# A change to a kernel

A Trainium2 kernel in raw Bass. Each change is traced through the code before it is run; then its result is given, and at the end why.

## The inputs

From the reference program:

~~~python
kernel_name = 'mk_decoder_postln_d2_seqx_r8_086ed8'
~~~

The reference program's inputs, by name, type and shape:

~~~text
x: float32 [32, 56, 128]
ctx_1024: float32 [32, 1500, 128]
L0_attn_wq: float32 [128, 128]
L0_attn_bq: float32 [128]
L0_attn_wk: float32 [128, 128]
L0_attn_bk: float32 [128]
L0_attn_wv: float32 [128, 128]
L0_attn_bv: float32 [128]
L0_attn_wo: float32 [128, 128]
L0_attn_bo: float32 [128]
L0_xattn_Wk: float32 [128, 128]
L0_xattn_Wv: float32 [128, 128]
L0_xattn_bv: float32 [128]
L0_xattn_Wq: float32 [128, 128]
L0_xattn_bq: float32 [128]
L0_xattn_Wo: float32 [128, 128]
L0_xattn_bo: float32 [128]
L0_ffn_w_up: float32 [8, 512, 128]
L0_ffn_w_down: float32 [8, 128, 512]
L0_ffn_b_up: float32 [8, 512]
L0_ffn_b_down: float32 [8, 128]
L0_ffn_w_router: float32 [8, 128]
L1_attn_ln_g: float32 [128]
L1_attn_ln_b: float32 [128]
L1_attn_mix_w: float32 [128, 1, 3]
L1_attn_mix_b: float32 [128]
L1_attn_Wi: float32 [128, 128]
L1_attn_bi: float32 [128]
L1_attn_Wsin: float32 [128, 32]
L1_attn_bsin: float32 [32]
L1_attn_Wd: float32 [128, 32]
L1_attn_bd: float32 [32]
L1_attn_Wsel: float32 [128, 32]
L1_attn_bsel: float32 [32]
L1_attn_Wso: float32 [32, 128]
L1_attn_bso: float32 [128]
L1_attn_Wg: float32 [128, 128]
L1_attn_bg: float32 [128]
L1_attn_Wout: float32 [128, 128]
L1_attn_bout: float32 [128]
L1_xattn_ln_gamma: float32 [128]
L1_xattn_ln_beta: float32 [128]
L1_xattn_w_q: float32 [128, 1024]
L1_xattn_w_kv: float32 [128, 2048]
L1_xattn_w_out: float32 [1024, 128]
L1_xattn_b_out: float32 [128]
L1_xattn_gate: float32 [1]
L1_ffn_shared_gate: float32 [256, 128]
L1_ffn_shared_up: float32 [256, 128]
L1_ffn_shared_down: float32 [128, 256]
L1_ffn_gate_w: float32 [8, 128, 256]
L1_ffn_up_w: float32 [8, 128, 256]
L1_ffn_down_w: float32 [8, 256, 128]
L1_ffn_router_w: float32 [8, 128]
L1_ffn_routing_bias: float32 [8]
~~~

## The kernel

This version passes the check below. Parts that the changes do not touch are left out, as marked.

~~~python
from contextlib import ExitStack
import numpy as np
import concourse.bass as bass
from concourse import mybir
fp32 = mybir.dt.float32
fp32r = mybir.dt.float32r
u32 = mybir.dt.uint32
fp16 = mybir.dt.float16
ALU = mybir.AluOpType
ACT = mybir.ActivationFunctionType
AX = mybir.AxisListType
B, S, D = 32, 56, 128
SP = 64
PAIRS = B // 2
# ... lines 15 to 17 left out
CT = CB * S
C, KT, KP = 1500, 12, 125
CP = KT * 128
H0, DH0, WIN = 16, 8, 32
H1, DH1 = 16, 64
E, U0, I1 = 8, 512, 256
EPS = 1e-5
NEG = -1.0e30
def this(i, n=1, per=1):
    return i * per + (per + n)
def last(i, n=1, per=1):
    return i * per + n
# ... lines 30 to 33 left out
    def sb(self, ctx, name, shape, dt=fp32):
        return ctx.enter_context(self.nc.sbuf_tensor(name, shape, dt))
    def sem(self, ctx, name):
        handle = ctx.enter_context(self.nc.semaphore(name))
        self.used.append(handle.num)
        return handle
# ... lines 40 to 57 left out
        psum = ctx.enter_context(nc.psum_tensor("setup_psum", [128, 8, 512], fp32))
# ... lines 59 to 131 left out
def open_sems(engine, per, *sems):
    for s in sems:
        engine.sem_inc(s, per)
class Tail:
    def __init__(self, k, ctx, tag, inner=None, router=None, final=False, per=None):
        sem = lambda name: k.sem(ctx, f"{tag}_{name}")
# ... lines 138 to 145 left out
        self.r_ready = sem("r_ready")
# ... lines 147 to 154 left out
        self.feat_stored = sem("feat_stored")
# ... lines 156 to 171 left out
            self.logits_kept = sem("logits_kept")
# ... lines 173 to 246 left out
    def tensor_transpose(self, pe, i, p, bank):
        pe.wait_ge(self.out_ready, this(i, p + 1, self.per))
        pe.transpose(bank, self.out[:, p, :], self.k.ident[:, :]).then_inc(self.xnT_ready, 1)
    def scalar_store(self, act, i, p, bank):
        k = self.k
        act.wait_ge(self.xnT_ready, this(i, p + 1, self.per))
        if self.router is not None:
            act.wait_ge(self.logits_ready, last(i, self.per, self.per) if p == 0 else this(i, p, self.per))
            k.nc.scalar.activation(self.xnT[:, :], bank, ACT.Copy).then_inc(self.xnT_kept, 1)
        src = bank.rearrange("p (b s) -> p b s", b=2)[:, :, 0:S]
        dst = k.x_feat[:, bass.ds(2 * (i * self.per + p), 2), :]
        if self.inner:
            gain, bias = self.inner
            k.nc.scalar.activation(dst, src, ACT.Identity, bias=bias, scale=gain)\
                .then_inc(self.feat_stored, 1)
        else:
            k.nc.scalar.activation(dst, src, ACT.Copy).then_inc(self.feat_stored, 1)
    def tensor_logits(self, pe, i, p, bank):
        pe.wait_ge(self.xnT_kept, this(i, p + 1, self.per))
        pe.matmul(bank, self.xnT[:, :], self.router[:, :], start=True, stop=True).then_inc(self.logits_ready, 1)
    def vector_logits(self, dve, i, p, bank):
        dve.wait_ge(self.logits_ready, this(i, p + 1, self.per))
        self.k.nc.vector.tensor_copy(self.k.logits[:, bass.ds(i * self.per + p, 1), :],
                                     bank.unsqueeze(1)).then_inc(self.logits_kept, 1)
# ... lines 271 to 294 left out
def self_attention_phase(k):
    nc = k.nc
    HP = H0 // 2
    steps = PairSteps(project=0, scores=1, transpose=2, attend=3, output=4, norm=5)
    PER, pair, n = steps.PER, steps.pair, steps.count
    with ExitStack() as ctx:
        t = Tail(k, ctx, "sa", per=PER)
        sem = lambda name: k.sem(ctx, "sa_" + name)
# ... lines 303 to 313 left out
        prT = k.sb(ctx, "sa_prT", [2 * S, PER, HP, 128])
        on = k.sb(ctx, "sa_on", [128, PER, D])
        oT = k.sb(ctx, "sa_oT", [128, PER, 128])
        psum = ctx.enter_context(nc.psum_tensor("sa_psum", [128, 8, 512], fp32))
        late_weights_loaded = sem("late_weights_loaded")
        qs_zeroed, kq_ready, v_ready = sem("qs_zeroed"), sem("kq_ready"), sem("v_ready")
        q_kept, k_kept, v_kept, xdup_ready = sem("q_kept"), sem("k_kept"), sem("v_kept"), sem("xdup_ready")
# ... lines 321 to 337 left out
        def _(pool):
            open_sems(pool, PER, xbo_ready, keys_ready)
            t.open_pool(pool)
            def step(i, s):
# ... lines 342 to 345 left out
                if at:
# ... lines 347 to 349 left out
                    for half in range(2):
                        done = pool.tensor_tensor(kexp[:, p, half, :, :],
# ... lines 352 to 365 left out
        def _(pe):
# ... lines 367 to 369 left out
            def step(i, s):
# ... lines 371 to 378 left out
                if at:
# ... lines 380 to 383 left out
                    for half in range(2):
                        for hh in range(2):
                            done = nc.tensor.matmul(psum[half * SP:(half + 1) * SP, hh, 0:8 * S], qs[:, p, half, :],
# ... lines 387 to 395 left out
                if at:
# ... lines 397 to 399 left out
                    for hp in range(HP):
                        done = nc.tensor.transpose(psum[0:2 * S, 4 + hp // 4, (hp % 4) * 128:(hp % 4 + 1) * 128],
# ... lines 402 to 405 left out
                    for half in range(2):
                        done = nc.tensor.matmul(psum[0:2 * S, 2, half * D:(half + 1) * D],
# ... lines 408 to 422 left out
                if at:
# ... lines 424 to 427 left out
                    for half in range(2):
                        for hp in range(HP):
                            done = nc.tensor.matmul(psum[half * SP:(half + 1) * SP, 6, hp * 16:(hp + 1) * 16],
# ... lines 431 to 491 left out
        def _(act):
# ... lines 493 to 495 left out
            def step(i, s):
                at = pair(i, s, "project")
                if at:
# ... lines 499 to 504 left out
                    nc.scalar.activation(qs[:, p, :, 0:S], psum[:, 3, 2 * S:4 * S].rearrange("p (b s) -> p b s", b=2),
                                         ACT.Identity, bias=k.bq0_scaled[:, :], scale=DH0 ** -0.5).then_inc(q_kept, 1)
# ... lines 507 to 514 left out
                if at:
                    j, p = at
                    act.wait_ge(v_ready, last(j, p + 1, PER))
                    nc.scalar.activation(xdup[:, p, :, :, :], k.x_feat[:, bass.ds(2 * (j * PER + p), 2), :]
                                         .unsqueeze(2).to_broadcast([128, 2, 2, S]), ACT.Copy).then_inc(xdup_ready, 1)
                at = pair(i, s, "transpose")
                if at:
# ... lines 522 to 524 left out
                    nc.scalar.activation(prT[:, p, :, :].rearrange("p (a h) s -> p a (h s)", a=2),
                                         psum[0:2 * S, 4:6, :], ACT.Copy).then_inc(prT_kept, 1)
# ... lines 527 to 537 left out
def context_attention_phase(k):
# ... lines 539 to 542 left out
    with ExitStack() as ctx:
        t = Tail(k, ctx, "ca", router=k.router0, per=PER)
        sem = lambda name: k.sem(ctx, "ca_" + name)
# ... lines 546 to 549 left out
        prT = k.sb(ctx, "ca_prT", [128, 2, KT, 128])
# ... lines 551 to 556 left out
        psum = ctx.enter_context(nc.psum_tensor("ca_psum", [128, 8, 512], fp32))
# ... lines 558 to 588 left out
        def _(pool):
            open_sems(pool, PER, xb_ready)
            t.open_pool(pool)
            def step(i, s):
# ... lines 593 to 596 left out
                if at:
                    j, p = at
                    pool.wait_ge(t.r_ready, last(j, p + 1, PER))
# ... lines 600 to 606 left out
        def _(pe):
# ... lines 608 to 611 left out
            def transposes(j, p, r):
                for c in range(4):
                    kt = 4 * r + c
                    done = nc.tensor.transpose(psum[:, 4 + r % 2, c * 128:(c + 1) * 128],
                                               pr[:, p, kt * 128:(kt + 1) * 128], k.ident[:, :])
                done.then_inc(prT_ready, 1)
            def values(p, part):
                for kt in range(part * KT // 2, (part + 1) * KT // 2):
                    for half in range(2):
                        done = nc.tensor.matmul(psum[half * SP:(half + 1) * SP, 6, 0:D],
                                                prT[:, p, kt, half * SP:(half + 1) * SP],
                                                ctxN[:, p, half, kt * D:(kt + 1) * D],
                                                start=(kt == 0), stop=(kt == KT - 1))
                return done
            def step(i, s):
                at = pair(i, s, "project")
                if at:
                    j, p = at
                    pe.wait_ge(qk_kept, n(i, s, 1))
                    pe.wait_ge(t.r_ready, n(i, s, 5))
                    pe.wait_ge(t.logits_kept, n(i, s, 6))
# ... lines 633 to 635 left out
                if at:
# ... lines 637 to 640 left out
                    for c in range(4):
                        for half in range(2):
                            done = nc.tensor.matmul(psum[half * SP:(half + 1) * SP, c, 0:Q4], qk[:, p, half, :],
                                                    ctxT[:, p, half, c * Q4:(c + 1) * Q4], start=True, stop=True)
                    done.then_inc(scores_ready, 1)
                at = pair(i, s, "output")
                if at:
# ... lines 648 to 650 left out
                    pe.wait_ge(t.logits_kept, n(i, s, 6))
# ... lines 652 to 675 left out
                if at:
# ... lines 677 to 679 left out
                    pe.wait_ge(t.feat_stored, n(i, s, 5))
# ... lines 681 to 683 left out
                if at:
                    values(at[1], 1).then_inc(pv_ready, 1)
                at = pair(i, s, "output")
                if at:
# ... lines 688 to 690 left out
                    pe.wait_ge(t.feat_stored, n(i, s, 5))
# ... lines 692 to 699 left out
                if at:
                    pe.wait_ge(t.feat_stored, n(i, s, 5))
                    pe.wait_ge(t.r_ready, n(i, s, 4))
# ... lines 703 to 706 left out
        def _(dve):
# ... lines 708 to 712 left out
            def step(i, s):
# ... lines 714 to 737 left out
                if at:
# ... lines 739 to 741 left out
                    nc.vector.scalar_tensor_tensor(t.r[:, p, :], psum[:, 7, 128:256], rinv[:, p, :], xb[:, p, :],
                                                   ALU.mult, ALU.add).then_inc(t.r_ready, 1)
                    t.vector_moments(dve, j, p)
                at = pair(i, s, "transpose")
                if at:
                    j, p = at
                    dve.wait_ge(t.r_ready, last(j, p + 1, PER))
# ... lines 749 to 766 left out
            dve.wait_ge(top_ready, last(PAIRS // PER, PER, PER))
# ... lines 768 to 770 left out
        def _(act):
# ... lines 772 to 774 left out
            def step(i, s):
                at = pair(i, s, "output")
                if at:
# ... lines 778 to 780 left out
                    nc.scalar.activation(oT[:, p, :], psum[:, 7, 0:128], ACT.Copy).then_inc(oT_kept, 1)
                at = pair(i, s, "transpose")
                if at:
# ... lines 784 to 786 left out
                    nc.scalar.activation(prT[:, p, 4:8, :].rearrange("p a b -> p (a b)"), psum[:, 5, :],
                                         ACT.Copy).then_inc(odd_kept, 1)
# ... lines 789 to 800 left out
                if at:
# ... lines 802 to 804 left out
                    nc.scalar.activation(qk[:, p, :, 0:S], psum[:, 7, 0:2 * S].rearrange("p (b s) -> p b s", b=2),
                                         ACT.Copy).then_inc(qk_kept, 1)
                at = pair(i, s, "values")
                if at:
# ... lines 809 to 811 left out
                    nc.scalar.activation(o_tok[:, p, :], psum[:, 6, 0:128], ACT.Copy).then_inc(o_kept, 1)
            steps.run(act, step)
def routing_phase(k, layer):
    nc = k.nc
    with ExitStack() as ctx:
        sem = lambda name: k.sem(ctx, f"route{layer}_{name}")
        sb = lambda name, shape, dt=fp32: k.sb(ctx, f"route{layer}_{name}", shape, dt)
# ... lines 819 to 823 left out
        first = sb("first", [128, PAIRS, E])
# ... lines 825 to 828 left out
        psum = ctx.enter_context(nc.psum_tensor(f"route{layer}_psum", [128, 8, 512], fp32))
# ... lines 830 to 868 left out
        def _(dve):
# ... lines 870 to 875 left out
            values = k.logits
            if layer == 1:
# ... lines 878 to 881 left out
                values = first
# ... lines 883 to 916 left out
        def _(pe):
            for g in range(FOLDS):
# ... lines 919 to 921 left out
                for j in range(4):
                    h = 4 * (g % (FOLDS // 2)) + j
                    rows, h = slice(h // 8 * DH1, (h // 8 + 1) * DH1), h % 8
                    done = nc.tensor.matmul(psum[:, g, j * D:(j + 1) * D], a[rows, h, :], b[rows, h, :], start=True, stop=True)
                done.then_inc(fold_ready, 1)
        @block.scalar
        def _(act):
            if layer == 1:
                act.wait_ge(biased_ready, 1)
                nc.scalar.activation(first[:, :, :], biased[:, :, :], ACT.Sigmoid).then_inc(exp_ready, 1)
# ... lines 932 to 934 left out
            for name, (source, high, low) in k.parts.items():
                split_ready(act, name)
                for e in range(NE):
                    nc.scalar.activation(high[:, e], source[:, e], ACT.Copy).then_inc(high_kept[name], 1)
# ... lines 939 to 944 left out
def expert_phase(k, layer):
# ... lines 946 to 949 left out
    with ExitStack() as ctx:
# ... lines 951 to 954 left out
        sem = lambda name: k.sem(ctx, f"{tag}_{name}")
        sb = lambda name, shape, dt=fp32: k.sb(ctx, f"{tag}_{name}", shape, dt)
# ... lines 957 to 963 left out
        part = sb("part", [128, 2, CT])
        acc = sb("acc", [128, CB, S])
        mixed = sb("mixed", [128, CB, SP])
        psum = ctx.enter_context(nc.psum_tensor(f"{tag}_psum", [128, 8, 512], fp32))
# ... lines 968 to 985 left out
        def slot(i, e):
# ... lines 987 to 1037 left out
        def _(pe):
# ... lines 1039 to 1048 left out
            def chunk(i, tail, first=False, end=False):
                x = (x_hi[:, :], x_lo[:, :])
                def spread_weights(e):
                    if e >= 2:
                        pe.wait_ge(spread_kept, this(i, e - 1, E))
                    if not first:
                        if 0 <= e - 3 < CK:
                            pe.wait_ge(t.r_ready, last(i, e - 2, CK))
                    for p in range(CK):
                        done = nc.tensor.transpose(psum[:, 6 + e % 2, p * 128:(p + 1) * 128],
                                                   wc[:, p, e:e + 1].to_broadcast([128, 128]), k.ident[:, :])
                    done.then_inc(spread_ready, 1)
# ... lines 1061 to 1072 left out
                def project(e):
                    pe.wait_ge(part_ready, slot(i, e))
                    if not first and not final and 0 <= e - 3:
                        pe.wait_ge(t.feat_stored, last(i, min(e - 2, CK), CK))
                    for j in range(HT):
                        pe.wait_ge(lo_ready, this(i, e * HT + j + 1, NT))
                        done = split_product(psum[:, 4 + e % 2, 0:CT], part_of("down", e, j),
                                             (hid_hi[:, e % 2, j, :], hid_lo[:, e % 2, j, :]), j == 0, j == HT - 1)
                    done.then_inc(down_ready, 1)
# ... lines 1082 to 1085 left out
                if not first:
                    pe.wait_ge(t.r_ready, last(i, 0, CK))
# ... lines 1088 to 1097 left out
            def tail(i, e, at, after=False):
                if at == 0 and 0 <= e - 1 < CK:
                    if e == 1:
                        pe.wait_ge(acc_ready, this(i, NE - 1, NE - 1))
                    if after:
                        pe.wait_ge(spread_kept, this(i, E, E))
                        if e >= 3:
                            pe.wait_ge(t.r_ready, this(i, e - 2, CK))
# ... lines 1106 to 1109 left out
                if at == 2 and 0 <= e - 3 < CK and not final:
                    if after:
                        pe.wait_ge(part_ready, this(i, NE, NE))
                        if e >= 5:
                            pe.wait_ge(t.feat_stored, this(i, e - 4, CK))
# ... lines 1115 to 1119 left out
        def _(dve):
# ... lines 1121 to 1132 left out
            def low(i, u):
                dve.wait_ge(hi_ready, this(i, u + 1, NT))
                e, j = u // HT, u % HT
                if j == 0:
                    dve.wait_ge(down_ready, slot(i, e))
# ... lines 1138 to 1140 left out
            def chunk(i, tail, first=False, end=False):
# ... lines 1142 to 1163 left out
                def weigh(e):
# ... lines 1165 to 1179 left out
                    if layer == 0:
                        dve.wait_ge(spread_kept, this(i, e + 1, E))
                        nc.vector.scalar_tensor_tensor(part[:, e % 2, :], src, k.down_bias0[:, e:e + 1],
                                                       spread[:, e % 3, :], ALU.add, ALU.mult).then_inc(part_ready, 1)
                    elif e < E:
                        dve.wait_ge(spread_kept, this(i, e + 1, E))
                        nc.vector.tensor_tensor(part[:, e % 2, :], src, spread[:, e % 3, :], ALU.mult).then_inc(part_ready, 1)
                    else:
                        nc.vector.tensor_copy(part[:, e % 2, :], src).then_inc(part_ready, 1)
# ... lines 1189 to 1201 left out
                if not end:
                    x_low(i + 1)
                weigh(NE - 1)
            def tail(i, e, at, after=False):
                p = e - 1
                if at == 1 and 0 <= p < CK:
                    dve.wait_ge(y_ready, n(i, p))
                    nc.vector.tensor_tensor(t.r[:, p:p + 1, :], psum[:, 6 + e % 2, 0:128].unsqueeze(1),
                                            k.x_tok[:, bass.ds(i * CK + p, 1), :], ALU.add).then_inc(t.r_ready, 1)
# ... lines 1211 to 1223 left out
        def _(act):
# ... lines 1225 to 1229 left out
            def x_high(i):
                act.wait_ge(up_ready, last(i, NT, NT) if layer == 0 else last(i, 2 * NT, 2 * NT))
                nc.scalar.activation(x_hi[:, :].rearrange("p (b s) -> p b s", b=CB), k.x_feat[:, bass.ds(i * CB, CB), :],
                                     ACT.Copy).then_inc(x_hi_ready, 1)
            x_high(0)
            def chunk(i, tail, first=False, end=False):
                def high(u):
                    e, j = u // HT, u % HT
                    act.wait_ge(hid_ready, this(i, u + 1, NT))
                    if j == 0:
                        act.wait_ge(down_ready, slot(i, e))
                    nc.scalar.activation(hid_hi[:, e % 2, j, :], hid[:, u % HR, :], ACT.Copy).then_inc(hi_ready, 1)
                for e in range(NE):
                    for j in range(HT):
                        u = e * HT + j
                        if layer == 0:
# ... lines 1246 to 1249 left out
                            if j == 0:
                                act.wait_ge(down_ready, slot(i, e))
# ... lines 1252 to 1263 left out
                    if e == NE - 1 and not end:
# ... lines 1265 to 1277 left out
def state_space_phase(k):
    nc = k.nc
    N1 = 32
    with ExitStack() as ctx:
        sem = lambda name: k.sem(ctx, "ss_" + name)
        sb = lambda name, shape: k.sb(ctx, "ss_" + name, shape)
# ... lines 1284 to 1293 left out
        psum = ctx.enter_context(nc.psum_tensor("ss_psum", [128, 8, 512], fp32))
        zeroed, h_ready, xb_ready, xb2_ready = sem("zeroed"), sem("h_ready"), sem("xb_ready"), sem("xb2_ready")
        step_done, proj_ready, act_ready = sem("step_done"), sem("proj_ready"), sem("act_ready")
        state_out_ready, out_ready, r_ready = sem("state_out_ready"), sem("out_ready"), sem("r_ready")
# ... lines 1298 to 1300 left out
        xT_ready, feat_stored, tok_stored = sem("xT_ready"), sem("feat_stored"), sem("tok_stored")
# ... lines 1302 to 1347 left out
        def _(pe):
            open_sems(pe, 5, proj_ready)
            open_sems(pe, 1, state_out_ready, out_ready, xT_ready)
            def outputs(i):
                pe.wait_ge(step_done, this(i, Z, NV))
                pe.wait_ge(r_ready, last(i))
                for p in range(CK):
                    done = nc.tensor.matmul(psum[:, 6, p * D:(p + 1) * D], z[:, 2 * p:2 * p + 2, :], k.wout1[:, :],
                                            start=True, stop=True)
                done.then_inc(out_ready, 1)
            def tail(i, alone=True):
                if alone:
                    outputs(i)
                pe.wait_ge(feat_stored, last(i))
                pe.wait_ge(xn_ready[1], this(i, CK, CK))
                for p in range(CK):
                    done = nc.tensor.transpose(psum[:, 7, p * 128:(p + 1) * 128], norms[1][4][:, p, :], k.ident[:, :])
                done.then_inc(xT_ready, 1)
# ... lines 1366 to 1380 left out
        def _(dve):
            open_sems(dve, NV, step_done)
            open_sems(dve, 1, r_ready)
# ... lines 1384 to 1400 left out
            def tail(i, between=lambda: None):
                dve.wait_ge(out_ready, this(i))
                dve.wait_ge(xb2_ready, this(i))
                nc.vector.tensor_tensor(r[:, :, :], psum[:, 6, :].rearrange("p (c d) -> p c d", c=CK), xb2[:, :, :], ALU.add)\
                    .then_inc(r_ready, 1)
                dve.wait_ge(r_ready, this(i))
# ... lines 1407 to 1453 left out
        def _(act):
            open_sems(act, 5, act_ready)
            open_sems(act, 1, feat_stored)
            def tail(i):
                act.wait_ge(xT_ready, this(i))
                nc.scalar.activation(k.x_feat[:, bass.ds(i * CB, CB), :],
                                     psum[:, 7, :].rearrange("p (b s) -> p b s", b=CB)[:, :, 0:S],
                                     ACT.Identity, bias=k.beta1[:, :], scale=k.gamma1[:, :]).then_inc(feat_stored, 1)
# ... lines 1462 to 1469 left out
def cross_attention_phase(k):
    nc = k.nc
    W = C // 3
    UQ = 128 // H1
    UPS = S // UQ
    NU = 2 * UPS
    GA = 4
    GROUP_UNITS = [[h * UPS + u for u in g] for h in range(2) for g in (range(GA), range(GA, UPS))]
# ... lines 1478 to 1488 stand in the diff
    PIECES = [(j * W, (j + 1) * W) for j in range(3)]
    with ExitStack() as ctx:
        t = Tail(k, ctx, "xa", router=k.router1, per=1)
        sem = lambda name: k.sem(ctx, "xa_" + name)
        sb = lambda name, shape, dt=fp32: k.sb(ctx, "xa_" + name, shape, dt)
        q_full = sb("q_full", [128, 2, S, H1])
        q_hi, q_lo = sb("q_hi", [128, 2, S, H1], fp32r), sb("q_lo", [128, 2, S, H1], fp32r)
        ctxT, ctxP = sb("ctxT", [128, C]), sb("ctxP", [128, CP])
        c_hi, c_lo = sb("c_hi", [128, 2, C], fp32r), sb("c_lo", [128, 2, C], fp32r)
# ... lines 1498 to 1503 stand in the diff
        on = sb("on", [128, H1, 2, SP])
        gated_bias, xg = sb("gated_bias", [128, D]), sb("xg", [128, 1, D])
        psum = ctx.enter_context(nc.psum_tensor("xa_psum", [128, 8, 512], fp32))
        ctxT_loaded, ctxP_loaded = sem("ctxT_loaded"), sem("ctxP_loaded")
        top_spread, top_ready, unit_ready, scale_ready = sem("top_spread"), sem("top_ready"), sem("unit_ready"), sem("scale_ready")
        q_ready, q_kept, q_hi_ready, q_lo_ready = sem("q_ready"), sem("q_kept"), sem("q_hi_ready"), sem("q_lo_ready")
        c_hi_ready, c_lo_ready, splitting = sem("c_hi_ready"), sem("c_lo_ready"), sem("splitting")
        issuing = sem("issuing")
        n_scaled, n_hi_ready, n_lo_ready = sem("n_scaled"), sem("n_hi_ready"), sem("n_lo_ready")
# ... lines 1513 to 1523 stand in the diff
        def q_count(i, c):
            return this(i, c + 1, NB)
        def group_at(i, s):
# ... lines 1527 to 1532 stand in the diff
            if s + NU in EVACUATE:
                return i - 1, EVACUATE[s + NU]
            return None
        def run(engine, step, prologue, epilogue):
            prologue()
            for s in range(NU):
                step(0, s, first=True)
            with engine.Fori(1, PAIRS - 1) as i:
                for s in range(NU):
                    step(i, s)
            for s in range(NU):
                step(PAIRS - 1, s, end=True)
            epilogue()
        @block.sync
        def _(sp):
# ... lines 1548 to 1559 left out
            def transpose(i, s):
                sp.wait_ge(h2_ready, this(i, 3 * s + 3, 3 * NU))
                sp.sem_inc(issuing, 1)
                b, u = s // UPS, s % UPS
                if u < GA:
                    sp.wait_ge(pv_ready, last(i, 2 * b + 1, NG))
                else:
                    sp.wait_ge(pv_ready, this(i, 2 * b, NG))
                sp.sem_inc(issuing, 1)
# ... lines 1569 to 1575 stand in the diff
                    load_P(i, 1)
                if s == 8 and not end:
                    load_T(i + 1, 1)
                if s == 11 and not end:
# ... lines 1580 to 1583 left out
            with sp.Fori(0, PAIRS - 1) as i:
                for s in range(NU):
                    step(i, s)
            for s in range(NU):
                step(PAIRS - 1, s, end=True)
        @block.gpsimd
        def _(pool):
# ... lines 1591 to 1596 stand in the diff
                pool.wait_ge(bias_ready, 1)
                pool.wait_ge(t.r_ready, last(i))
                pool.tensor_tensor(xg[:, :, :], k.x_tok[:, bass.ds(i, 1), :], gated_bias[:, :].unsqueeze(1), ALU.add)\
                    .then_inc(xg_ready, 1)
            def split_q(i, b):
                pool.wait_ge(q_kept, q_count(i, NB - 1))
                pool.wait_ge(scores_ready, last(i, 2 * (b + 1) * UPS, 2 * NU))
# ... lines 1604 to 1608 left out
            def split_c(i, b):
                pool.wait_ge(ctxT_loaded, i * 32 + 16 * (b + 1))
                pool.wait_ge(scores_ready, last(i, 2 * (b + 1) * UPS, 2 * NU))
# ... lines 1612 to 1626 left out
            def windows(i, first=False, end=False):
                split_q(i, 1)
                split_c(i, 1)
                if first:
                    pool.wait_ge(scale_ready, 3)
                split_n(i, 0)
                if not end:
# ... lines 1634 to 1636 left out
                if not first:
# ... lines 1638 to 1642 left out
            windows(0, first=True)
            with pool.Fori(1, PAIRS - 1) as i:
                windows(i)
            windows(PAIRS - 1, end=True)
            gated(PAIRS - 1)
            t.pool_rstd(pool, PAIRS - 1, 0)
            t.pool_store(pool, PAIRS - 1, 0)
        @block.tensor
        def _(pe):
            open_sems(pe, NB, q_ready)
            open_sems(pe, 2 * NU, scores_ready)
# ... lines 1654 to 1659 stand in the diff
                                            k.x_feat[:, bass.ds(2 * i, 2), :], start=True, stop=True)
                done.then_inc(q_ready, 1)
            def scores(i, s):
                b, p0, bank = s // UPS, (s % UPS) * UQ, 3 * (s % 2)
                if s % UPS == 0:
# ... lines 1665 to 1668 left out
                for j, (a, z) in enumerate(PIECES):
                    pe.wait_ge(h2_ready, this(i, 3 * (s - 2) + j + 1, 3 * NU))
                    out = psum[:, bank + j, 0:W]
                    nc.tensor.matmul(out, qh, c_hi[:, b, a:z], start=True, stop=False)
                    nc.tensor.matmul(out, qh, c_lo[:, b, a:z], start=False, stop=False)
                    done = nc.tensor.matmul(out, ql, c_hi[:, b, a:z], start=False, stop=True)
                    if j:
                        done.then_inc(scores_ready, 1)
            def values(i, g, part):
                units, b = GROUP_UNITS[g], g // 2
                m = len(units)
                if part == 0:
# ... lines 1681 to 1687 stand in the diff
                    nh, nl = (v[:, b, kt * 128:(kt + 1) * 128] for v in (n_hi, n_lo))
                    ph, pl = (prT[:, s0:s0 + m, x * KT + kt, :] for x in range(2))
                    nc.tensor.matmul(out, nh, ph, start=(kt == 0), stop=False)
                    nc.tensor.matmul(out, nh, pl, start=False, stop=False)
# ... lines 1692 to 1726 stand in the diff
                for c in range(NB):
                    if c:
                        pe.wait_ge(q_kept, q_count(0, c - 1))
                    project(0, c)
            def epilogue():
# ... lines 1732 to 1743 stand in the diff
            open_sems(dve, NU, two_ready, max_ready, total_ready, rinv_ready)
            open_sems(dve, 3 * NU, h2_ready)
            t.open_vector(dve)
            def maximum(i, s):
                bank = 3 * (s % 2)
                top = (bank + 1) * 512 + W
                dve.wait_ge(scores_ready, this(i, 2 * s + 1, 2 * NU))
                nc.vector.tensor_reduce(psum[:, bank + 1, W:W + 1], psum[:, bank:bank + 2, 0:W], AX.XY, ALU.max)\
                    .then_inc(two_ready, 1)
                dve.wait_ge(two_ready, this(i, s + 1, NU))
                dve.wait_ge(scores_ready, this(i, 2 * s + 2, 2 * NU))
                nc.vector.tensor_reduce(negmax[:, s % 2, :], flat_psum[:, top:top + 512], AX.X, ALU.max, negate=True)\
                    .then_inc(max_ready, 1)
            def inverse(i, s):
                dve.wait_ge(exp_ready, this(i, s + 1, NU))
                nc.vector.tensor_scalar(total[:, s % 2, :], rs[:, s % 2, :], 1.0 / P_ONE, None, ALU.mult).then_inc(total_ready, 1)
                dve.wait_ge(total_ready, this(i, s + 1, NU))
                nc.vector.reciprocal(rinv[:, s % 2, :], total[:, s % 2, :]).then_inc(rinv_ready, 1)
            def low_part(i, s):
                bank = 3 * (s % 2)
                dve.wait_ge(rinv_ready, this(i, s + 1, NU))
                for j, (a, z) in enumerate(PIECES):
                    if j != 1:
                        dve.wait_ge(h1_ready, this(i, 2 * s + (1 if j == 0 else 2), 2 * NU))
                    nc.vector.scalar_tensor_tensor(h[:, H_SLOT[s], 1, a:z], psum[:, bank + j, 0:W], rinv[:, s % 2, :],
                                                   h[:, H_SLOT[s], 0, a:z], ALU.mult, ALU.subtract).then_inc(h2_ready, 1)
            def residual(i):
                dve.wait_ge(y_ready, this(i))
                dve.wait_ge(xg_ready, this(i))
                nc.vector.scalar_tensor_tensor(t.r[:, 0, :], psum[:, 7, 0:128], k.gate_tanh[:, :], xg[:, 0, :],
                                               ALU.mult, ALU.add).then_inc(t.r_ready, 1)
                t.vector_moments(dve, i, 0)
# ... lines 1776 to 1791 stand in the diff
                dve.memset(h[:, :, :, C:CP].rearrange("p a b c -> p (a b) c"), 0.0)
                dve.wait_ge(top_spread, 1)
                nc.vector.tensor_reduce(ctx_top[:, :], psum[:, 7, 0:128], AX.X, ALU.max).then_inc(top_ready, 1)
                dve.wait_ge(top_ready, 1)
# ... lines 1796 to 1800 left out
                dve.sem_inc(scale_ready, 1)
            def epilogue():
                i = PAIRS - 1
                inverse(i, NU - 1)
# ... lines 1805 to 1811 stand in the diff
            open_sems(act, NB, q_kept)
# ... lines 1813 to 1818 stand in the diff
            def evacuate(i, g):
                units, b = GROUP_UNITS[g], g // 2
                m, p0 = len(units), (units[0] % UPS) * UQ
                act.wait_ge(pv_ready, this(i, g + 1, NG))
                if g == 0:
                    act.wait_ge(y_ready, last(i))
                nc.scalar.activation(on[:, :, b, p0:p0 + m * UQ],
                                     psum[:, 6, 0:128 * m].rearrange("p (s h) -> p h s", h=H1),
                                     ACT.Identity, scale=unscale[:, :]).then_inc(on_kept, 1)
            def keep_q(i, c):
                if c == 0:
                    act.wait_ge(q_lo_ready, last(i, 2, 2))
                act.wait_ge(q_ready, q_count(i, c))
                for b in range(2):
                    done = nc.scalar.activation(
                        q_full[:, b, :, c * HB:(c + 1) * HB].rearrange("p s h -> p h s"),
                        psum[:, 7, 0:HB * 2 * S].rearrange("p (h b s) -> p h b s", h=HB, b=2)[:, :, b, :],
                        ACT.Copy, scale=SCALE)
                done.then_inc(q_kept, 1)
            def exponentials(i, s):
                bank = 3 * (s % 2)
                act.wait_ge(max_ready, this(i, s + 1, NU))
                nc.scalar.activation(psum[:, bank:bank + 3, 0:W], psum[:, bank:bank + 3, 0:W], ACT.Exp,
                                     bias=negmax[:, s % 2, :], accum_out=rs[:, s % 2, :]).then_inc(exp_ready, 1)
# ... lines 1843 to 1875 stand in the diff
    sb = lambda name, shape, dt=fp32: k.sb(ctx, name, shape, dt)
    k.window_mask = sb("window_mask", [128, S])
    k.head_mask = sb("head_mask", [128, H0])
    k.value_mask = sb("value_mask", [128, H0 // 2, 2, DH0])
# ... lines 1880 to 1887 left out
def declare(k, ctx):
    sb = lambda name, shape, dt=fp32: k.sb(ctx, name, shape, dt)
    k.x_tok = sb("x_tok", [128, PAIRS, D])
    k.x_feat = sb("x_feat", [128, B, S])
    k.ident = sb("ident", [128, 128])
# ... lines 1893 to 1905 left out
    k.key_query = sb("key_query", [128, H1, D])
    k.value_out = sb("value_out", [128, H1, D])
# ... lines 1908 to 1911 left out
    k.logits = sb("logits", [128, PAIRS, E])
    k.expert_weights = sb("expert_weights", [128, PAIRS, E])
    k.ctx_max = sb("ctx_max", [128, 1])
def declare_loads(k, ctx):
    sem = lambda name: k.sem(ctx, name)
# ... lines 1917 to 1934 left out
    sb = lambda name, shape: k.sb(ctx, name, shape)
# ... lines 1936 to 1941 left out
def declare_context_ring(k, ctx):
    k.ctxT = k.sb(ctx, "ctxT", [128, 2, 2, C])
    k.ctxN = k.sb(ctx, "ctxN", [128, 2, 2, KT * D])
# ... lines 1945 to 1953 left out
    sb = lambda name, shape: k.sb(ctx, name, shape)
# ... lines 1955 to 1963 left out
def layouts(a):
# ... lines 1965 to 1968 left out
    halves = lambda w: c(w.reshape(DH1, 2, H1 // 2, D).transpose(1, 0, 2, 3).reshape(2 * DH1, H1 // 2, D))
    heads = lambda w: halves(w.reshape(D, H1, DH1).transpose(2, 1, 0))
    out = {
        "x_pairs": c(a["x"].reshape(PAIRS, 2, S, D).transpose(1, 2, 0, 3)),
        "xT": c(a["x"].transpose(2, 0, 1)),
        "ctxT": c(ctx.transpose(0, 2, 1)),
        "ctxP": c(np.pad(ctx, ((0, 0), (0, CP - C), (0, 0))).reshape(B, KT, 128, D).transpose(0, 2, 1, 3)),
# ... lines 1976 to 1992 left out
        "L1_wqT": heads(a["L1_xattn_w_q"]), "L1_wkT": heads(c(w_kv[:, :H1 * DH1])), "L1_wvT": heads(c(w_kv[:, H1 * DH1:])),
        "L1_wo": halves(a["L1_xattn_w_out"].reshape(H1, DH1, D).transpose(1, 0, 2)),
# ... lines 1995 to 2040 left out
~~~

## The check

Each version is built for the chip and then run in the instruction-level simulator with its race detector on. The run must end, and the outputs must be finite and agree with the reference within bounds. A version can fail by a data race, a semaphore race, a deadlock, NaN or inf, wrong values, a read of memory that it has not written, or a refusal by the build. The simulator fills memory that was never written with NaN and refuses most reads of bytes that still belong to an earlier tile.

## Change 1, to the kernel above

~~~diff
--- before.py
+++ after.py
@@ -1478,11 +1478,16 @@
     NG = len(GROUP_UNITS)
     VALUES = {s: (g, s - UPS - GROUP_UNITS[g][0]) for g in range(NG) for s in (u + UPS for u in GROUP_UNITS[g])}
     EVACUATE = {max(GROUP_UNITS[g]) + UPS: g for g in range(NG)}
-    H_SLOT = [0, 1, 2, 0, 1, 2, 0, 1, 2, 3, 0, 1, 2, 3]
+    TURNED = (GA, UPS + GA)
+    ROUNDS = {GA: (GA + 2, GA + 6, GA + 7), UPS + GA: (NU - 1, NU, NU + 1)}
+    NR = 3
+    TURN_AT = {slot: (u, r) for u in TURNED for r, slot in enumerate(ROUNDS[u])}
+    H_SLOT = [0, 1, 2, 0, 3, 1, 2, 0, 1, 2, 0, 3, 1, 2]
     P_SLOT = [GA * (s // UPS) + s % UPS if s % UPS < GA else 2 * GA + s % UPS - GA for s in range(NU)]
     HB = 4
     NB = H1 // HB
-    PROJECT, OUTPUT, RESIDUAL, NORMALISE, STORE = {3: 0, 4: 1, 5: 2, 6: 3}, {7: 0, 8: 1, 9: 2, 10: 3}, 11, 12, 13
+    PROJECT, OUTPUT, RESIDUAL, NORMALISE, STORE, LOGITS = {2: 0, 3: 1, 4: 2, 5: 3}, {7: 0, 8: 1, 9: 2}, 10, 11, 12, 13
+    OUTPUT_HEADS = (0, 6, 11, H1)
     LOWEST = -3.0e38
     SCALE = DH1 ** -0.5
     P_ONE, N_ONE, TINY = 16384.0, 8192.0, 1.0e-25
@@ -1498,6 +1503,7 @@
         n_hi, n_lo = sb("n_hi", [128, 2, CP], fp16), sb("n_lo", [128, 2, CP], fp16)
         h = sb("h", [128, 4, 2, CP], fp16)
         prT = sb("prT", [128, 2 * GA + UPS - GA, 2 * KT, 128], fp16)
+        ident16 = sb("ident16", [128, 128], fp16)
         negmax, rs, rinv = sb("negmax", [128, 2, 1]), sb("rs", [128, 2, 1]), sb("rinv", [128, 2, 1])
         total = sb("total", [128, 2, 1])
         ctx_top, n_unit, n_scale, unscale = (sb(x, [128, 1]) for x in ("ctx_top", "n_unit", "n_scale", "unscale"))
@@ -1513,11 +1519,16 @@
         scores_ready, max_ready, exp_ready = sem("scores_ready"), sem("max_ready"), sem("exp_ready")
         total_ready, rinv_ready = sem("total_ready"), sem("rinv_ready")
         h1_ready, h2_ready = sem("h1_ready"), sem("h2_ready")
-        transposed = [sem(f"transposed{s}") for s in range(NU)]
+        transposed = {s: sem(f"transposed{s}") for s in range(NU) if s not in TURNED}
+        ident16_ready = sem("ident16_ready")
+        turn_ready = {u: sem(f"turn_ready{u}") for u in TURNED}
+        turn_kept = {u: sem(f"turn_kept{u}") for u in TURNED}
         pv_ready, on_kept = sem("pv_ready"), sem("on_kept")
         on_zeroed, y_ready, bias_ready, xg_ready = sem("on_zeroed"), sem("y_ready"), sem("bias_ready"), sem("xg_ready")
         two_ready = sem("two_ready")
         flat_psum = psum[:, :, :].rearrange("p a b -> p (a b)")
+        turn_bank = psum[:, 7, :].bitcast(fp16).rearrange("p (k x c) -> p k x c", x=2, c=128)
+        logits_bank = psum[:, 2, W:W + E]
         block = ctx.enter_context(nc.Block())
         def unit(i, s):
             return (i, s) if s >= 0 else (i - 1, s + NU)
@@ -1527,6 +1538,12 @@
             if s in VALUES:
                 return (i, *VALUES[s])
             return (i - 1, *VALUES[s + NU])
+        def turn_at(i, s):
+            if s in TURN_AT:
+                return (i, *TURN_AT[s])
+            if s + NU in TURN_AT:
+                return (i - 1, *TURN_AT[s + NU])
+            return None
         def evacuation_at(i, s):
             if s in EVACUATE:
                 return i, EVACUATE[s]
@@ -1569,7 +1586,8 @@
                 sp.dma_start_transpose(prT[:, P_SLOT[s], :, :], h[:, H_SLOT[s], :, :].rearrange("p a c -> p (a c)"))\
                     .then_inc(transposed[s], 16)
             def step(i, s, end=False):
-                transpose(i, s)
+                if s not in TURNED:
+                    transpose(i, s)
                 if s == 1 and not end:
                     load_T(i + 1, 0)
                 if s == 4:
@@ -1591,6 +1609,7 @@
             open_sems(pool, 2, c_hi_ready, c_lo_ready, n_scaled, n_hi_ready, n_lo_ready, q_hi_ready, q_lo_ready)
             t.open_pool(pool)
             open_sems(pool, 1, xg_ready)
+            pool.tensor_copy(ident16[:, :], k.ident[:, :]).then_inc(ident16_ready, 1)
             pool.memset(on[:, :, :, :], 0.0).then_inc(on_zeroed, 1)
             pool.tensor_scalar(gated_bias[:, :], k.bout_row1x[:, :], k.gate_tanh[:, :], None, ALU.mult).then_inc(bias_ready, 1)
             def gated(i):
@@ -1654,6 +1673,7 @@
             open_sems(pe, NG, pv_ready)
             open_sems(pe, 1, y_ready)
             t.open_tensor(pe)
+            open_sems(pe, NR, *turn_ready.values())
             def project(i, c):
                 for j in range(HB):
                     done = nc.tensor.matmul(psum[:, 7, j * 2 * S:(j + 1) * 2 * S], k.key_query[:, c * HB + j, :],
@@ -1681,7 +1701,11 @@
                     pe.wait_ge(n_lo_ready, this(i, b + 1, 2))
                     pe.wait_ge(on_kept, this(i, g, NG))
                     for s in units:
-                        pe.wait_ge(transposed[s], (i + 1) * 16)
+                        if s not in TURNED:
+                            pe.wait_ge(transposed[s], (i + 1) * 16)
+                for s in units:
+                    if s in TURNED:
+                        pe.wait_ge(turn_kept[s], this(i, part + 1, NR))
                 out = psum[:, 6, 0:128 * m].rearrange("p (a b) -> p a b", a=m)
                 s0 = P_SLOT[units[0]]
                 for kt in range(part * KT // m, (part + 1) * KT // m):
@@ -1692,35 +1716,60 @@
                     done = nc.tensor.matmul(out, nl, ph, start=False, stop=(kt == KT - 1))
                 if part == m - 1:
                     done.then_inc(pv_ready, 1)
+            def turn(i, u, r, first=False, end=False):
+                if r:
+                    pe.wait_ge(turn_kept[u], this(i, r, NR))
+                else:
+                    pe.wait_ge(h2_ready, this(i, 3 * u + 3, 3 * NU))
+                if u == TURNED[0] and r == 0:
+                    pe.wait_ge(turn_kept[TURNED[1]], last(i, NR, NR))
+                    if not end:
+                        pe.wait_ge(q_kept, q_count(i + 1, NB - 1))
+                if u == TURNED[0] and r == 1 and not first:
+                    pe.wait_ge(t.r_ready, this(i - 1))
+                if u == TURNED[1] and r == 0:
+                    pe.wait_ge(turn_kept[TURNED[0]], this(i, NR, NR))
+                    if not first:
+                        pe.wait_ge(t.feat_stored, this(i - 1))
+                for j in range(KT // NR):
+                    for x in range(2):
+                        kt = r * (KT // NR) + j
+                        done = nc.tensor.transpose(turn_bank[:, j, x, :], h[:, H_SLOT[u], x, kt * 128:(kt + 1) * 128],
+                                                   ident16[:, :])
+                done.then_inc(turn_ready[u], 1)
             def outputs(i, part):
                 if part == 0:
                     pe.wait_ge(on_kept, this(i, NG, NG))
-                for x in range(part * H1 // 4, (part + 1) * H1 // 4):
+                for x in range(OUTPUT_HEADS[part], OUTPUT_HEADS[part + 1]):
                     done = nc.tensor.matmul(psum[:, 7, 0:128], on[:, x, :, :], k.value_out[:, x, :],
                                             start=(x == 0), stop=(x == H1 - 1))
-                if part == 3:
+                if x == H1 - 1:
                     done.then_inc(y_ready, 1)
             def step(i, s, first=False, end=False):
                 scores(i, s)
-                if s == STORE and not first:
-                    pe.wait_ge(t.r_ready, this(i - 1))
-                    t.tensor_transpose(pe, i - 1, 0, psum[:, 7, 128:256])
+                if s == LOGITS and not first:
+                    pe.wait_ge(t.logits_kept, last(i - 1))
+                    t.tensor_logits(pe, i - 1, 0, logits_bank)
                 if s >= UPS or not first:
                     values(*group_at(i, s))
                 if s in PROJECT and not end:
                     c = PROJECT[s]
                     if not first:
-                        pe.wait_ge(t.logits_kept, last(i - 1))
+                        pe.wait_ge(turn_kept[TURNED[1]], last(i, NR, NR))
                     pe.wait_ge(q_kept, q_count(i + 1, c - 1))
                     project(i + 1, c)
                 if s in OUTPUT and not first:
-                    if not end:
-                        pe.wait_ge(q_kept, q_count(i + 1, NB - 1))
+                    if s == min(OUTPUT):
+                        pe.wait_ge(turn_kept[TURNED[0]], this(i, 1, NR))
                     outputs(i - 1, OUTPUT[s])
                 if s == STORE and not first:
-                    pe.wait_ge(t.feat_stored, this(i - 1))
-                    t.tensor_logits(pe, i - 1, 0, psum[:, 7, 0:E])
+                    pe.wait_ge(turn_kept[TURNED[0]], this(i, NR, NR))
+                    t.tensor_transpose(pe, i - 1, 0, psum[:, 7, 128:256])
+                at = turn_at(i, s)
+                if at and (s >= UPS - 1 or not first):
+                    turn(*at, first=first, end=end)
             def prologue():
+                pe.wait_ge(ident16_ready, 1)
                 nc.tensor.transpose(psum[:, 7, 0:128], k.ctx_max[:, :].to_broadcast([128, 128]), k.ident[:, :])\
                     .then_inc(top_spread, 1)
                 pe.wait_ge(top_ready, 1)
@@ -1732,12 +1781,14 @@
                 i = PAIRS - 1
                 for s in range(UPS):
                     values(*group_at(i + 1, s))
-                for part in range(4):
+                    at = turn_at(i + 1, s)
+                    if at and at[0] == i:
+                        turn(*at)
+                for part in range(len(OUTPUT)):
                     outputs(i, part)
                 pe.wait_ge(t.r_ready, this(i))
                 t.tensor_transpose(pe, i, 0, psum[:, 7, 128:256])
-                pe.wait_ge(t.feat_stored, this(i))
-                t.tensor_logits(pe, i, 0, psum[:, 7, 0:E])
+                t.tensor_logits(pe, i, 0, logits_bank)
             run(pe, step, prologue, epilogue)
         @block.vector
         def _(dve):
@@ -1776,16 +1827,16 @@
             def step(i, s, first=False, end=False):
                 if s or not first:
                     inverse(*unit(i, s - 1))
+                if s == RESIDUAL and not first:
+                    residual(i - 1)
                 maximum(i, s)
                 if s or not first:
                     low_part(*unit(i, s - 1))
                 if not first:
-                    if s == RESIDUAL:
-                        residual(i - 1)
                     if s == NORMALISE:
                         t.vector_normalise(dve, i - 1, 0)
-                    if s == STORE:
-                        t.vector_logits(dve, i - 1, 0, psum[:, 7, 0:E])
+                    if s == LOGITS:
+                        t.vector_logits(dve, i - 1, 0, logits_bank)
             def prologue():
                 for bank in (1, 4):
                     dve.memset(psum[:, bank, W:512], LOWEST)
@@ -1805,7 +1856,7 @@
                 low_part(i, NU - 1)
                 residual(i)
                 t.vector_normalise(dve, i, 0)
-                t.vector_logits(dve, i, 0, psum[:, 7, 0:E])
+                t.vector_logits(dve, i, 0, logits_bank)
             run(dve, step, prologue, epilogue)
         @block.scalar
         def _(act):
@@ -1813,6 +1864,7 @@
             open_sems(act, NU, exp_ready)
             open_sems(act, 2 * NU, h1_ready)
             open_sems(act, NG, on_kept)
+            open_sems(act, NR, *turn_kept.values())
             t.open_scalar(act)
             act.wait_ge(on_zeroed, 1)
             act.wait_ge(scale_ready, 3)
@@ -1843,33 +1895,47 @@
             def high_part(i, s, first):
                 bank = 3 * (s % 2)
                 earlier = [x for x in range(s) if H_SLOT[x] == H_SLOT[s]]
-                if earlier:
-                    act.wait_ge(transposed[earlier[-1]], (i + 1) * 16)
+                before = earlier[-1] if earlier else max(x for x in range(NU) if H_SLOT[x] == H_SLOT[s])
+                if before in TURNED:
+                    act.wait_ge(turn_ready[before], this(i, NR, NR) if earlier else last(i, NR, NR))
+                elif earlier:
+                    act.wait_ge(transposed[before], (i + 1) * 16)
                 elif not first:
-                    act.wait_ge(transposed[max(x for x in range(NU) if H_SLOT[x] == H_SLOT[s])], i * 16)
+                    act.wait_ge(transposed[before], i * 16)
                 act.wait_ge(rinv_ready, this(i, s + 1, NU))
                 for a, z in ((0, 2), (2, 3)):
                     nc.scalar.activation(h[:, H_SLOT[s], 0, a * W:z * W].rearrange("p (a c) -> p a c", c=W),
                                          psum[:, bank + a:bank + z, 0:W], ACT.Identity, scale=rinv[:, s % 2, :])\
                         .then_inc(h1_ready, 1)
+            def keep_turned(i, u, r):
+                act.wait_ge(turn_ready[u], this(i, r + 1, NR))
+                nc.scalar.activation(
+                    prT[:, P_SLOT[u], :, :].rearrange("p (x k) c -> p k x c", x=2)[:, r * KT // NR:(r + 1) * KT // NR, :, :],
+                    turn_bank, ACT.Copy).then_inc(turn_kept[u], 1)
             def step(i, s, first=False, end=False):
-                at = evacuation_at(*unit(i, s - 1))
+                if s == LOGITS and not first:
+                    t.scalar_store(act, i - 1, 0, psum[:, 7, 128:256])
+                exponentials(i, s)
+                at = evacuation_at(i, s)
                 if at and (s > UPS or not first):
                     evacuate(*at)
-                if s == STORE and not first:
-                    t.scalar_store(act, i - 1, 0, psum[:, 7, 128:256])
-                exponentials(i, s)
+                high_part(i, s, first)
                 if s in PROJECT and not end:
                     keep_q(i + 1, PROJECT[s])
-                high_part(i, s, first)
+                at = turn_at(i, s)
+                if at and (s >= UPS - 1 or not first):
+                    keep_turned(*at)
             def prologue():
                 for c in range(NB):
                     keep_q(0, c)
             def epilogue():
-                for s in range(-1, UPS):
-                    at = evacuation_at(*unit(PAIRS, s))
+                for s in range(UPS):
+                    at = evacuation_at(PAIRS, s)
                     if at:
                         evacuate(*at)
+                    at = turn_at(PAIRS, s)
+                    if at and at[0] < PAIRS:
+                        keep_turned(*at)
                 t.scalar_store(act, PAIRS - 1, 0, psum[:, 7, 128:256])
             run(act, step, prologue, epilogue)
 def declare_attention0(k, ctx):
~~~

### Trace

1. Hunks in order.
 - Constants: TURNED = (4, 11), ROUNDS, TURN_AT, a new H_SLOT, and moved PROJECT, OUTPUT, RESIDUAL, STORE and LOGITS slots.
 - Buffers: `ident16` is added (256 bytes per partition).
 - Semaphores: `transposed` loses units 4 and 11; `ident16_ready`, `turn_ready` and `turn_kept` arrive. Views: `turn_bank` (bank 7 as fp16) and `logits_bank` (bank 2, columns W:W+E).
 - `turn_at` is added. SP skips the DMA transpose of turned units. Pool writes `ident16`.
 - PE: new waits in `values`, new `turn`, outputs in three parts, logits in bank 2 at slot 13, transpose store at slot 12, a new epilogue.
 - DVE: residual moves ahead of `maximum`; logits are read from bank 2.
 - ACT: store at 13, evacuation in its own slot, new waits in `high_part`, `keep_turned`, and its epilogue.

2. Constants. S = 56, UQ = 8, UPS = 7, NU = 14, GA = 4, W = 500, KT = 12. ROUNDS = {4: (6, 10, 11), 11: (13, 14, 15)}; slots 14 and 15 are slots 0 and 1 of the next trip. EVACUATE = {10:0, 13:1, 17:2, 20:3}. Group 1 values run in slots 11 to 13, and group 3 in slots 4 to 6 of the next trip.

3. New operands. `turn_bank` splits 1024 fp16 into k = 4, x = 2, c = 128, which matches KT // NR = 4. The transpose has fp16 input and fp16 output; the Trainium skill (PSUM page) says transposes write the input dtype, and its pairing rule is met by unit steps and even runs of 128. ACT reading fp16 from PSUM is legal. `ident16` is written by Pool before `pe.wait_ge(ident16_ready, 1)`. The kept layout x*KT+kt equals the `prT[..., x * KT + kt, :]` that `values` reads.

4. Are the turned rounds in time? `values(i,1,part)` waits `turn_kept[4]` for `this(i, part + 1, NR)` and reads kt 4*part to 4*part+3, exactly round `part`. Rounds land at slots 6, 10, 11, parts run at 11, 12, 13. Unit 11 lands at 13, 0, 1 and is read at 4, 5, 6. Opening by NR = 3 makes `last(0, 3, 3)` = 3 pass on the first trip. Closed.

5. Does `keep_turned` overwrite prT slot 8 while the other group reads it? Units 4 and 11 share P_SLOT 8, and the removed SP transpose carried the `pv_ready` wait. Round 0 of unit 4 is issued at PE slot 6 after part 2 of group 3, and round 0 of unit 11 at slot 13 after part 2 of group 1. ACT waits `turn_ready`, and matmuls complete in program order by the TensorE page, so every earlier read is finished.

6. h slots. Slot 3 holds units 4 and 11. `high_part(i, 11)` waits `turn_ready[4]` for `this(i, 3, 3)`, sent at PE slot 11 after round 1 was kept by ACT in slot 10. Unit 4 waits `last(i, 3, 3)` on unit 11. Neither forms a cycle: PE slot 11 needs only ACT slot 10 work.

7. Bank 7. Order within a trip: turns (0, 1), project (2 to 5), turn (6), outputs (7 to 9), residual read (10), turns (10, 11), store transpose (12), turn (13). Each handover has a wait: `turn_kept[11]` before project, `q_kept` before round 0, `turn_kept[4]` count 1 before outputs, `r_ready` before round 1, `turn_kept[4]` full before the store, `feat_stored` before unit 11. Outputs heads 0..16 accumulate with nothing between. On the end trip the skipped project needs no `q_kept`. Closed.

8. Deadlock from the moved residual? DVE slot 10 waits `y_ready` from PE slot 9 and `xg_ready` from Pool; PE slot 9 needs no later DVE step. Lines 1634 to 1642 of Pool are left out. Evacuation in slot s waits for values that PE issues in slot s from earlier ACT work. The epilogue runs rounds 1 and 2 of unit 11 only, since `at[0] == i` drops (16, 4, 0). No cycle shows.

9. `logits_bank`, columns 500:508 of bank 2. Even units put scores in banks 0 to 2, so at slot 13 (unit 13 in banks 3 to 5) bank 2 still holds unit 12. Who still reads it? ACT `high_part(i, 12)` is in step 12. DVE runs `low_part(*unit(i, s - 1))`, that is unit 12, in step 13, after `maximum(i, 13)`; its j = 2 instruction reads `psum[:, 2, 0:500]`.

10. Is the logits matmul ordered after that read? PE slot 13 does `scores(i, 13)`, whose wait is `3 * (s - 2) + j + 1`, so it covers only unit 11. Then come `logits_kept, last(i - 1)`, an older logits copy, and inside `tensor_logits` `xnT_kept`. ACT increments `xnT_kept` at the head of step 13, behind `high_part(i, 12)`, `xnT_ready` and `logits_ready`. `high_part` needs `rinv_ready(12)`, from DVE's `inverse` at the head of step 13, before `low_part(12)`. No link waits `h2_ready` of unit 12. PE may write bank 2 while DVE reads bank 2.

11. Do disjoint columns save it? The PSUM page says a TensorE write and a VectorE read of one bank and quadrant collide even on disjoint columns. Both span 128 partitions. The timing is also close: ACT sends `xnT_kept` one copy after `high_part(12)`, whose finish is also what lets DVE's j = 2 start.

12. The other side of the same bank: `vector_logits` reads bank 2 at the end of DVE step 13, after `low_part(12)`. PE's `scores(i + 1, 0)` writes bank 2 at j = 2 waiting only `h2_ready` of unit 12, which precedes the copy on DVE. `turn(i, 11, 0)` waits `feat_stored`, an ACT signal, and `logits_kept` is next awaited at slot 13 of the next trip. This pair is also unordered. In the epilogue the bank is idle, so logits there are safe.

13. Weighing. The turn machinery, prT and h reuse and bank 7 close. Bank 2 does not: the logits matmul against `low_part(12)`, and the logits copy against the next scores, lack any ordering, first met at trip 1. The bytes are disjoint, so values would likely stay right in a model without banks; a bank-aware race detector should report the conflict. The forecast is a data race in the form of a PSUM bank conflict.

Verdict before the run: it fails with a data race (chance of passing: 17 in 100).

### Result

The version failed with a data race.

~~~text
PsumBankConflict: PSUM bank conflict (core 0): PE WRITE(xa_psum) and the earlier DVE READ(xa_psum) both use PSUM bank 2, partitions 0-31, and nothing orders them: the earlier instruction is DVE instruction #1064 and engine PE is only synchronized with DVE instructions through #1059.
Prior Instruction I-9104 : DVE TensorScalarPtr wait:S[xa_h1_ready]>=R[DVE_tmp_9074] out=[dt.float16@xa_h_set+5608:[[12288, 128], [1, 500]]] in=[dt.float32@xa_psum_set+1024:[[4096, 128], [1, 500]], dt.float32@xa_rinv_set:[[2, 128], [1, 1]], dt.float16@xa_h_set+4072:[[12288, 128], [1, 500]]] op0=AluOpType.mult reverse0=False op1=AluOpType.subtract reverse1=False apply_transpose=False is_tensor_scalar_addr=False is_scalar_tensor_tensor=True is_tensor_tensor_scan=False negate_second_output=False  update:S[xa_h2_ready]++1
Current Instruction I-7976 :  PE Matmult wait:S[xa_xnT_kept]>=R[PE_tmp_7532] out=[dt.float32@xa_psum_set+1524:[[4096, 128], [1, 8]]] in=[dt.float32@router1_set:[[8, 128], [1, 8]], dt.float32@xa_xnT_set:[[128, 128], [1, 128]]] start_tensor_calc=True stop_tensor_calc=True tile_size=(128, 128) tile_position=(0, 0)  update:S[xa_logits_ready]++1
~~~

## Trying a fix

Steps 9 to 11 found this fault: I-9104 is `low_part` of unit 12 (bank 2, +1024), I-7976 the logits matmul (+1524). PE knows DVE through #1059, the read is #1064. While the logits stay in bank 2, a repair must supply both orders: `h2_ready` before logits, `logits_kept` before the next `scores`.

~~~diff
--- before.py
+++ after.py
@@ -1747,7 +1747,9 @@
                     done.then_inc(y_ready, 1)
             def step(i, s, first=False, end=False):
+                if s == 0 and not first:
+                    pe.wait_ge(t.logits_kept, last(i - 1))
                 scores(i, s)
                 if s == LOGITS and not first:
-                    pe.wait_ge(t.logits_kept, last(i - 1))
+                    pe.wait_ge(h2_ready, this(i, 3 * LOGITS, 3 * NU))
                     t.tensor_logits(pe, i - 1, 0, logits_bank)
                 if s >= UPS or not first:
~~~

At slot 13, `3 * LOGITS` is 39, the last `h2_ready` of unit 12. DVE reaches it with `scores(i, 13)`, already issued, so no cycle forms. At slot 0, `last(i - 1)` names the copy made in the previous trip, and the opening count on trip 1. Later increments follow each wait or its counted increments. The remaining risk is a hidden fault in Pool's left-out lines or in the rounds through bank 7; a pass is likely. Chance of passing: 84 in 100.

The patched version passed the check.

The pass confirms that the two waits together close the reported conflict and that no deadlock follows; the patched version was not run on a chip. The reported conflict is the one of steps 9 to 11; step 12 names another pair, the logits copy and the next `scores`, which the message does not report, so that a repair that keeps bank 2 for the logits must order that pair too rests on left-out lines 1665 to 1668. The patch cures the fault and keeps bank 2 for the logits. At slot 13 PE now holds `values` back until `low_part` of unit 12 is done, and at slot 0 it holds all three score pieces, though j = 2 alone writes bank 2. The slot 0 wait was not tested alone.

## Why change 1 failed

The rule comes from the Trainium skill's PSUM page: a TensorE write and a VectorE read of one bank and quadrant collide even on disjoint columns. Before the change the logits stood in bank 7, written after `feat_stored`, and `project` waited `logits_kept` before it wrote that bank again. The page records `PSUM_COLLISION` and mostly wrong data for colliding readers, so on a chip the run would go wrong when the two overlap; it was not run there.

The trace in hindsight. The forecast was right, by the true cause. Steps 9 to 11 decided it.

Step 6 is false in "PE slot 11 needs only ACT slot 10 work": that slot also waits `h2_ready` of unit 9 in `scores` and `transposed` of units 5 and 6 in `values`. Its conclusion stands on what is printed. Step 1 is wrong to list LOGITS among the moved slots: the name is new and the logits stay at slot 13, while NORMALISE, which moves from 12 to 11, is not listed. Nothing in the forecast rests on it.

Step 12, a second fault, says the next scores wait "only `h2_ready` of unit 12"; lines 1665 to 1668 of `scores` are left out, so that rests on unseen lines. No run settled it: the patched version adds the `logits_kept` wait at slot 0 together with the wait for unit 12, and passes with both.

To carry over. When a small PSUM result moves into unused columns of a bank that other work uses, find each other engine's last access to that bank in the quadrants that the writer touches and follow the writer's waits until one covers it, because disjoint columns do not prevent a collision. Then do the same for the bank's next accesses, a reader's as well as a writer's, against the write and the read of the small result by another engine.
